# A change to a kernel

A Trainium2 kernel in raw Bass. Each change is traced through the code before it is run; then its result is given, and at the end why.

## The inputs

From the reference program:

~~~python
kernel_name = 'mk_macaron_d1_jaxref_r8_3621d6'
_drawn_inputs = setup_inputs
def setup_inputs(seed: int=0):
    np.random.seed(seed)
    _w = jnp.asarray
    def _L0_attn_setup():
        import jax, jax.numpy as jnp
        import numpy as np
        B, N, DE, H, DH = (2, 128, 128, 16, 64)
        DK = H * DH
        MIN_EXP = -30.0
        EPS = 0.0001
        key = jax.random.key(seed)
        ks = jax.random.split(key, 8)
        def g(i, shape, sc=1.0):
            return jax.random.normal(ks[i], shape, jnp.float32) * sc
        freqs = 10000.0 ** (-np.arange(DH // 2, dtype=np.float64) / (DH // 2))
        omega = jnp.asarray(np.tile(freqs[None, :], (H, 1)), jnp.float32)
        return {'x': g(0, (B, N, DE)), 'Wq': g(1, (DE, 2 * DK), 1.0 / np.sqrt(DE)), 'Wk': g(2, (DE, 2 * DK), 1.0 / np.sqrt(DE)), 'Wv': g(3, (DE, 2 * DK), 1.0 / np.sqrt(DE)), 'Wo': g(4, (2 * DK, DE), 1.0 / np.sqrt(2 * DK)), 'omega': omega, 'mu_raw': g(5, (H,)) - 2.0, 'sigma_raw': g(6, (H,)), 'eta_raw': jnp.ones((H,), jnp.float32), 'gamma_raw': jnp.ones((H,), jnp.float32), 'tau': jnp.ones((H,), jnp.float32), 'nu_raw': jnp.ones((H,), jnp.float32) * 4.0}
    _L0_attn_in = _L0_attn_setup()
    def _L0_ffn_setup():
        import jax, jax.numpy as jnp
        import numpy as np
        B, S, D = (4, 256, 128)
        E, K = (8, 2)
        H = 176
        key = jax.random.key(seed)
        kx, kr, k1, k2, k3 = jax.random.split(key, 5)
        s = 0.02
        return {'x': jax.random.normal(kx, (B, S, D), dtype=jnp.float32), 'w_router': jax.random.normal(kr, (E, D), dtype=jnp.float32) * s, 'w1': jax.random.normal(k1, (E, D, H), dtype=jnp.float32) * s, 'w2': jax.random.normal(k2, (E, H, D), dtype=jnp.float32) * s, 'w3': jax.random.normal(k3, (E, D, H), dtype=jnp.float32) * s}
    _L0_ffn_in = _L0_ffn_setup()
    _d = {'L0_attn_x': _L0_attn_in['x'], 'L0_attn_Wq': _L0_attn_in['Wq'], 'L0_attn_Wk': _L0_attn_in['Wk'], 'L0_attn_Wv': _L0_attn_in['Wv'], 'L0_attn_Wo': _L0_attn_in['Wo'], 'L0_attn_omega': _L0_attn_in['omega'], 'L0_attn_mu_raw': _L0_attn_in['mu_raw'], 'L0_attn_sigma_raw': _L0_attn_in['sigma_raw'], 'L0_attn_eta_raw': _L0_attn_in['eta_raw'], 'L0_attn_gamma_raw': _L0_attn_in['gamma_raw'], 'L0_attn_tau': _L0_attn_in['tau'], 'L0_attn_nu_raw': _L0_attn_in['nu_raw'], 'L0_ffn_w_router': _L0_ffn_in['w_router'], 'L0_ffn_w1': _L0_ffn_in['w1'], 'L0_ffn_w2': _L0_ffn_in['w2'], 'L0_ffn_w3': _L0_ffn_in['w3']}
    _x0 = _d['L0_attn_x']
    _d['L0_attn_x'] = jax.random.normal(jax.random.fold_in(jax.random.key(seed), 1), (8, 512, 128), dtype=_x0.dtype)
    del _x0
    return _d
def setup_inputs(seed=0):
    import zlib
    import numpy as np
    out = dict(_drawn_inputs(seed))
    spreads = {'L0_attn_eta_raw': (1.0, 0.6),
     'L0_attn_gamma_raw': (1.0, 0.6),
     'L0_attn_tau': (1.0, 0.2),
     'L0_attn_nu_raw': (4.0, 0.6)}
    factors = {'L0_ffn_w_router': 8.0, 'L0_ffn_w1': 8.0, 'L0_ffn_w2': 8.0, 'L0_ffn_w3': 8.0}
    for name, (base, spread) in spreads.items():
        noise = np.random.default_rng([zlib.crc32(name.encode()), seed]).standard_normal(out[name].shape)
        drawn = base * np.exp(spread * noise) if base else spread * noise
        out[name] = jnp.asarray(drawn.astype(out[name].dtype))
    for name, factor in factors.items():
        out[name] = (out[name] * factor).astype(out[name].dtype)
    return out
~~~

## The kernel

This version passes the check below. Parts that the changes do not touch are left out, as marked.

~~~python
from contextlib import ExitStack
import numpy as np
import concourse.bass as bass
from concourse import mybir
F32 = mybir.dt.float32
F32R = mybir.dt.float32r
ALU = mybir.AluOpType
ACT = mybir.ActivationFunctionType
AX = mybir.AxisListType
P = 128
D = 128
B, N = 8, 512
TILES = N // P
TT = B * TILES
H, DH = 16, 64
NE, FH = 8, 176
HC = NE * FH // P
LN_EPS = 1e-5
MU_EPS = 1e-4
MIN_EXP = -30.0
# ... lines 21 to 25 left out
SW = 1280
(NEG_MU, NEG_A, A_PLUS_B, LAM_SCALE, NEG_LN_NU, INV_COEF, COEF, NEG_NU_A, NEG_COEF, U_MIN) = range(10)
NPAR = 10
# ... lines 29 to 32 left out
def wait(eng, sem, value):
    if not (isinstance(value, int) and value <= 0):
        eng.wait_ge(sem, value)
def apart(eng, passed):
    eng.sem_inc(passed, 1)
def mm3(pe, out, lhs, rhs, start, stop):
    pe.matmul(out, lhs[1], rhs[0], start=start, stop=False)
    pe.matmul(out, lhs[0], rhs[1], start=False, stop=False)
    return pe.matmul(out, lhs[0], rhs[0], start=False, stop=stop)
# ... lines 42 to 44 left out
        self.wqk = args["wqk"]
# ... lines 46 to 59 left out
def dense_phase(nc, s, layer):
    first, last_phase = layer == 0, layer == 1
    tag = f"_d{layer}"
    with ExitStack() as ctx:
        sb = lambda name, shape, dt=F32: ctx.enter_context(nc.sbuf_tensor(name + tag, shape, dt))
        sem = lambda name: ctx.enter_context(nc.semaphore(name + tag))
# ... lines 66 to 74 left out
        GT = 3 * TILES
# ... lines 76 to 78 left out
        guw_done, silu_done, gated_done, hid_done, hi_done, lo_done = (sem(n) for n in (
            "guw_done", "silu_done", "gated_done", "hid_done", "hi_done", "lo_done"))
        y_slot, y_out, y_turned, x_done, stored = (sem(n) for n in (
            "y_slot", "y_out", "y_turned", "x_done", "stored"))
        var_done, ln_done, root_done, rstd_done, dve = (sem(n) for n in (
            "var_done", "ln_done", "root_done", "rstd_done", "dve"))
        xn_dve, xn_act, xt_done, xhi_done, xlo_done = (sem(n) for n in (
            "xn_dve", "xn_act", "xt_done", "xhi_done", "xlo_done"))
# ... lines 87 to 93 stand in the diff
            wo_raw = raw[:, H * P:2 * H * P].rearrange("p (h k) -> p h k", h=H)
            wr_raw = sb("wr_raw", [P, NE])
            head_in = sb("head_in", [P, 6, H])
            sc = sb("sc", [P, 16, 4 * H])
            stats = sb("stats", [P, TT, 6])
            wvT = sb("wvT", [P, N])
# ... lines 100 to 106 stand in the diff
                "sm_e", "sm_ln", "wr_hi", "wr_lo", "w13_hi", "w13_lo", "w2_hi", "w2_lo"))
            wv_t, wv_sb, wp_mm, wp_hi, wp_lo = (sem(n) for n in ("wv_t", "wv_sb", "wp_mm", "wp_hi", "wp_lo"))
            ang_done, turns_done, wrap_done, abs_done, cos_done, sin_done, trig_out = (sem(n) for n in (
                "ang_done", "turns_done", "wrap_done", "abs_done", "cos_done", "sin_done", "trig_out"))
            stats_raw = sem("stats_raw")
            x_in = [sem(f"x_in{q}") for q in range(4)]
        g_bank = (s.pS[:, 0:N], s.pQK[:, 0:N])
        u_bank = (s.pS[:, N:2 * N], s.pQK[:, N:2 * N])
        y_bank = (s.p6[:], s.p7[:])
        w_bank = (s.p5[:], s.pS[:, 2 * N:3 * N])
        SLOTS = B * HC
# ... lines 118 to 128 left out
        PIECES = ((0, 2), (2, 5), (5, HC))
# ... lines 130 to 134 left out
        def scratch(g):
            bank = w_bank[(1, 0, 1)[g]]
            n = (GROUPS[g][1] - GROUPS[g][0]) * TILES
            part = lambda lo: bank[:, lo * GT * NE:lo * GT * NE + n * NE].rearrange("p (t e) -> p t e", e=NE)
            return bank[:, 0:n * 2 * NE].rearrange("p (t a e) -> p t a e", a=2, e=NE), part(2), part(3), part(4)
        def at(table, e):
# ... lines 141 to 152 left out
        def _(sp):
            if first:
# ... lines 155 to 169 left out
                sp.dma_start(omega[:], s.omega).then_inc(angle_in, 16)
                sp.dma_start(t_row[:], s.t_row.partition_broadcast(P)).then_inc(angle_in, 16)
                sp.dma_start(s.dist[:], s.dist_d).then_inc(cst_in, 16)
                sp.dma_start(s.upper[:], s.upper_d).then_inc(cst_in, 16)
                sp.wait_ge(w13_lo, len(PIECES))
                sp.wait_ge(w2_lo, len(PIECES2))
                sp.dma_start(wv_raw, s.wv.rearrange("h d k -> d h k")).then_inc(wvo_in, 16)
                sp.dma_start(wo_raw, s.wo.rearrange("h d k -> d h k")).then_inc(wvo_in, 16)
# ... lines 178 to 188 stand in the diff
                    sp.dma_start(s.out.rearrange("b (i p) d -> p b i d", p=P)[:, c],
                                 s.x_sb[:, c * TILES:(c + 1) * TILES, :]).then_inc(stored, 16)
                sp.wait_ge(stored, 16 * B)
        @block.tensor
        def _(pe):
            def turn_x(j, bank):
                pe.wait_ge(xn_act, j + 1)
                if j < 2:
                    pe.wait_ge(xn_dve, j + 1)
                else:
                    pe.wait_ge(xlo_done, j)
                for q in range(TILES):
                    last = pe.transpose(bank[:, q * P:(q + 1) * P], xn[:, j % 2, q], s.ident[:])
                last.then_inc(xt_done, 1)
            def route(b):
                g = group_of(b)
                both = scratch(g)[0]
# ... lines 206 to 227 left out
            def products(e):
# ... lines 229 to 232 left out
                xT = (s.xT[0][:, toks], s.xT[1][:, toks])
# ... lines 234 to 279 left out
            for e in range(SLOTS):
# ... lines 281 to 293 left out
                if b is not None:
                    if b in (GROUPS[1][0] + 1, GROUPS[2][0] + 1):
                        pe.wait_ge(w_done, group_of(b) + 1)
# ... lines 297 to 301 left out
                if e + 2 < SLOTS:
                    products(e + 2)
                if e > 0:
# ... lines 305 to 316 stand in the diff
                par = e % 2
                a.wait_ge(guw_done, e + 1)
                wait(a, gated_done, e - 1)
                a.activation(silu[:, par], g_bank[par], ACT.Silu).then_inc(silu_done, 1)
            def copy_out(c):
                a.wait_ge(y_slot, (c + 1) * HC)
# ... lines 323 to 328 stand in the diff
                a.activation(root_y[:, tiles(b0, b1)], root_y[:, tiles(b0, b1)], ACT.Exp,
                             scale=-0.5).then_inc(root_done, 1)
            def normalise(j, q0, q1):
                b = j % B
                if q0 == 0:
                    wait(a, xt_done, j - 1)
                for q in range(q0, q1):
                    t = b * TILES + q
                    last = a.activation(xn[:, j % 2, q], s.x_sb[:, t, :], ACT.Identity,
                                        bias=shift[:, t:t + 1], scale=rstd[:, t:t + 1])
                if q1 == TILES:
                    last.then_inc(xn_act, 1)
            def high(j, bank):
                b = j % B
                a.wait_ge(xt_done, j + 1)
                a.activation(s.xT[0][:, b * N:(b + 1) * N], bank, ACT.Copy).then_inc(xhi_done, 1)
# ... lines 345 to 353 left out
            def weights_high(n):
                cols = slice(PIECES[n][0] * P, PIECES[n][1] * P)
                a.activation(s.w13[0][:].rearrange("p (a c) -> p a c", a=2)[:, :, cols], w13_raw[:, :, cols],
                             ACT.Copy).then_inc(w13_hi, 1)
            def down_high(n):
                cols = slice(PIECES2[n][0] * P, PIECES2[n][1] * P)
                a.activation(s.w2s[0][:, cols], w2_raw[:, cols], ACT.Copy).then_inc(w2_hi, 1)
            def angles(g):
                a.wait_ge(angle_in, 32)
                a.activation(angle[:, g], t_row[:], ACT.Identity, scale=omega[:, g:g + 1]).then_inc(ang_done, 1)
            def magnitude(g):
                a.wait_ge(wrap_done, 6 * (g + 1))
                a.activation(cos_t[:, g], angle[:, g], ACT.Abs).then_inc(abs_done, 1)
            def sine(g, out, scale):
                a.wait_ge(wrap_done, 6 * (g + 1))
                a.activation(out[:, g], angle[:, g], ACT.Sin, scale=scale).then_inc(sin_done, 1)
# ... lines 370 to 377 stand in the diff
                a.wait_ge(sm_e, 2)
                a.activation(sc[:, 4], sc[:, 3], ACT.Ln).then_inc(sm_ln, 1)
                a.wait_ge(sm_e, 3)
                a.activation(sc[:, 10, 0:H], sc[:, 8, 3 * H:4 * H], ACT.Ln).then_inc(sm_ln, 1)
                a.wait_ge(wr_in, 32)
                a.activation(s.wr[:, 0:NE], wr_raw[:], ACT.Copy).then_inc(wr_hi, 1)
                root(0, 0, 2)
            else:
                root(0, 0, B)
            a.wait_ge(rstd_done, 1)
# ... lines 388 to 402 left out
            for e in range(SLOTS):
# ... lines 404 to 426 left out
                if first and e == 72:
                    root(4, 3, 6)
                for j0, table in ((0, TURN_AT), (B, AGAIN_AT)):
                    b = at(table, e + 2)
                    if b is not None:
                        if first:
                            a.wait_ge(rstd_done, (2 if b < 5 else 3) if j0 == 0 else 4 + b // 3)
                        normalise(j0 + b, 0, TILES // 2)
# ... lines 435 to 440 stand in the diff
                    if e == (24, 43, 54, 66)[g]:
                        magnitude(g)
                    if e == (27, 44, 55, 70)[g]:
                        sine(g, sin_t, 1.0)
                    if e == (28, 46, 64, 71)[g]:
                        sine(g, nsin_t, -1.0)
                    if e == (29, 48, 65, 73)[g]:
                        cosine(g)
                if e - 1 in VALUE_AT:
                    a.wait_ge(wv_t, VALUE_AT.index(e - 1) + 1)
                    wait(a, wp_mm, VALUE_AT.index(e - 1))
                    a.activation(wvT[:], value_bank(VALUE_AT.index(e - 1)), ACT.Copy).then_inc(wv_sb, 1)
                if e - 2 in VALUE_AT:
# ... lines 454 to 467 stand in the diff
                cols = slice(PIECES[n][0] * P, PIECES[n][1] * P)
                halves = tuple(w[:].rearrange("p (a c) -> p a c", a=2)[:, :, cols] for w in s.w13)
                g.wait_ge(w13_hi, n + 1)
                g.tensor_tensor(halves[1], w13_raw[:, :, cols], halves[0].bitcast(F32),
                                ALU.subtract).then_inc(w13_lo, 1)
            def down_low(n):
                cols = slice(PIECES2[n][0] * P, PIECES2[n][1] * P)
                g.wait_ge(w2_hi, n + 1)
                g.tensor_tensor(s.w2s[1][:, cols], w2_raw[:, cols], s.w2s[0][:, cols].bitcast(F32),
                                ALU.subtract).then_inc(w2_lo, 1)
# ... lines 478 to 490 left out
        def _(v):
            count = [0]
            def step(ins):
                count[0] += 1
                ins.then_inc(dve, 1)
                v.wait_ge(dve, count[0])
            ts, tt, stt = v.tensor_scalar, v.tensor_tensor, v.scalar_tensor_tensor
# ... lines 498 to 507 left out
            def variance(b0, b1):
                ts(var[:, tiles(b0, b1)], s.mv[:, tiles(b0, b1), 1], LN_EPS, None, ALU.add).then_inc(var_done, 1)
            def refine(n, b0, b1, bank):
                at_ = tiles(b0, b1)
                size_ = (b1 - b0) * TILES
                t, mean = bank[:, N - 2 * size_:N - size_], bank[:, N - size_:N]
                v.wait_ge(root_done, n + 1)
                step(v.tensor_copy(t, root_y[:, at_]))
                step(tt(t, t, root_y[:, at_], ALU.mult))
                step(tt(t, t, var[:, at_], ALU.mult))
                step(ts(t, t, -0.5, 1.5, ALU.mult, ALU.add))
                step(tt(rstd[:, at_], t, root_y[:, at_], ALU.mult))
                step(ts(mean, s.mv[:, at_, 0], -1.0, None, ALU.mult))
                tt(shift[:, at_], mean, rstd[:, at_], ALU.mult).then_inc(rstd_done, 1)
            def normalise(j, q0, q1):
                b = j % B
                for q in range(q0, q1):
                    t = b * TILES + q
                    last = ts(xn[:, j % 2, q], s.x_sb[:, t, :], s.mv[:, t, 0:1], rstd[:, t:t + 1],
                              ALU.subtract, ALU.mult)
                last.then_inc(xn_dve, 1)
            def low(j, bank):
                b = j % B
                cols = slice(b * N, (b + 1) * N)
                v.wait_ge(xhi_done, j + 1)
                tt(s.xT[1][:, cols], bank, s.xT[0][:, cols].bitcast(F32), ALU.subtract).then_inc(xlo_done, 1)
# ... lines 534 to 537 left out
            def route_gap(g):
                n = size(g)
                both, logits, _, _ = scratch(g)
# ... lines 541 to 551 left out
            def route_first(g):
                n = size(g)
                _, logits, pick, _ = scratch(g)
                step(tt(pick, logits, wide(sm[:, 0, 0:n], n), ALU.is_equal))
            def route_rest(g):
                n = size(g)
                _, _, pick, rest = scratch(g)
                v.wait_ge(gap_done, g + 1)
                step(stt(rest, pick, -HIGHEST, gap[:, 0:n], ALU.mult, ALU.add))
            def route_second(g):
                n = size(g)
                _, _, _, rest = scratch(g)
                step(v.tensor_reduce(sm[:, 0, 0:n], rest, AX.X, ALU.max))
                step(tt(rest, rest, wide(sm[:, 0, 0:n], n), ALU.is_equal))
            def route_both(g):
                n = size(g)
                _, _, pick, rest = scratch(g)
                step(tt(pick, pick, second[:, 0:n], ALU.add))
            def route_weights(g):
                n = size(g)
                _, _, pick, _ = scratch(g)
# ... lines 573 to 592 left out
            def moments_out(c):
                v.wait_ge(x_done, c + 1)
                for t in range(c * TILES, (c + 1) * TILES):
                    last = v.bn_stats(stats[:, t, :], s.x_sb[:, t, :])
                last.then_inc(stats_raw, 1)
            def aggregate_out(c):
                aggregate_from = B + c + 1
                v.wait_ge(stats_raw, aggregate_from)
                for t in range(c * TILES, (c + 1) * TILES):
                    last = v.bn_aggr(s.mv[:, t, :], stats[:, t, :])
                step(last)
# ... lines 604 to 618 left out
            def softplus():
                raw = head_in[:, 1:5].rearrange("p a h -> p (a h)")
# ... lines 621 to 703 left out
            for e in range(SLOTS):
# ... lines 705 to 769 left out
                for g in range(4):
                    if e == (28, 40, 61, 72)[g]:
                        cols = slice(g * N, (g + 1) * N)
                        v.wait_ge(wp_hi, g + 1)
                        tt(s.wp[1][:, cols], value_bank(g), s.wp[0][:, cols].bitcast(F32), ALU.subtract).then_inc(wp_lo, 1)
                    for part in range(6):
                        if e == ((2, 6, 12, 19, 22, 23), (24, 29, 30, 31, 32, 33), (34, 35, 42, 44, 45, 53),
                                 (55, 56, 57, 63, 64, 65))[g][part]:
                            wrap(g, part)
# ... lines 779 to 782 left out
                if e == 68:
                    params_nu()
                if e == 74:
# ... lines 786 to 822 stand in the diff
        nmax = sb("nmax", [P, TILES])
# ... lines 824 to 841 stand in the diff
        def live(i, r):
            return not isinstance(i, int) or 0 <= i * 16 + r < PAIRS
        def parity(r):
# ... lines 845 to 847 left out
        FRONT, EXP, LN, LAM, MASK = 1, 2, 3, 4, 5
# ... lines 849 to 855 left out
        def _(sp):
            def load(i, off):
                h, par = i * 2 + off, off % 2
                wait(sp, S["w_lo"], h)
                apart(sp, S["sp_passed"])
                wait(sp, S["cos_done"], (h - 1) * B)
                apart(sp, S["sp_passed"])
                sp.dma_start(wqk_raw[:], s.wqk[h]).then_inc(S["w_in"], 16)
                for q, table in enumerate((1, 2, 2, 1)):
                    rows = slice(q * DH // 2, (q + 1) * DH // 2)
                    sp.dma_start(cos[par][rows, :], s.trig_d[0, h]).then_inc(trig_in[par], 16)
                    sp.dma_start(sin[par][rows, :], s.trig_d[table, h]).then_inc(trig_in[par], 16)
            def a_step(i, r):
                c = r + 2
                if live(i, c):
                    n = i * 16 + c
                    wait(sp, S["rot_done"], n)
                    apart(sp, S["sp_passed"])
                    wait(sp, S["bs_done"], n + 1)
                    sp.dma_start(crossed[0:DH, :], by_sin[DH:P, :]).then_inc(S["crossed_in"], 16)
# ... lines 876 to 882 stand in the diff
            def scores(i, r):
                n = i * 16 + r
                wait(pe, S["rot_done"], n + 1)
                wait(pe, S["trc_done"], n - 1)
                for I in ORDER:
                    last = pe.matmul(s.pS[:, span(I)], rot[:, I * P:(I + 1) * P], rot[:, N:N + (I + 1) * P],
                                     start=True, stop=True)
                last.then_inc(S["s_done"], 1)
            def norms(i, r):
                n = i * 16 + r
                wait(pe, S["sq_done"], n + 1)
                wait(pe, S["norm_done"], n)
                wait(pe, S["qn_done"], n)
                if live(i, r - 2) and parity(r - 2) == 0:
                    wait(pe, S["val_done"], values_made(i, r - 2))
                pe.matmul(s.p6[:], s.ones[:], squares[:, N:2 * N], start=True, stop=True).then_inc(S["kn_done"], 1)
                for I in range(TILES):
                    last = pe.matmul(s.p5[:, I:I + 1], squares[:, I * P:(I + 1) * P], s.ones[:, 0:1],
                                     start=True, stop=True)
                last.then_inc(S["q2_done"], 1)
            def project(i, r):
                n, par, b = i * 16 + r, parity(r), r % B
                if b == 0:
# ... lines 906 to 911 stand in the diff
                               (s.xT[0][:, toks], s.xT[1][:, toks]), True, True)
                last.then_inc(S["qk_done"], 1)
            def turn(i, r):
                n = i * 16 + r
                wait(pe, S["exp_done"], n + 1)
                if live(i, r + 1):
                    wait(pe, S["t_done"], n + 2)
                for col in range(0, SW, P):
                    last = pe.transpose(s.pS[:, col:col + P], z[:, col:col + P], s.ident[:])
                last.then_inc(S["tr_done"], 1)
            def values(i, r):
                b = r % B
                if live(i, r + 1):
                    wait(pe, S["qn_done"], i * 16 + r + 2)
                    wait(pe, S["norm_done"], i * 16 + r + 2)
                wo = tuple(w[:, bass.ds((i * 2 + r // B) * P, 2 * P)] for w in s.wp)
                for J in range(TILES):
# ... lines 929 to 936 stand in the diff
                val = val_even[r % B % 3] if parity(r) == 0 else val_odd[r % B]
                turned = probT[r % 2]
                for I in range(TILES):
                    for J in range(I + 1):
                        last = pe.matmul(s.p7[:, I * P:(I + 1) * P], turned[:, OFF[I] + J * P:OFF[I] + (J + 1) * P],
                                         val[:, J * P:(J + 1) * P], start=(J == 0), stop=(J == I))
                last.then_inc(S["av_done"], 1)
            def a_step(i, r):
                if live(i, r):
                    scores(i, r)
                if live(i, r + 1):
# ... lines 948 to 953 stand in the diff
                    values(i, r)
                if live(i, r - 2):
                    weigh(i, r - 2)
            steps(nc.tensor, a_step)
        @block.scalar
        def _(a):
            def build(part, i, off):
                h, par = i * 2 + off, off % 2
                if part == EXP:
                    a.wait_ge(S["w_in"], h * 16 + 16)
                    wait(a, S["qk_done"], (h - 1) * B)
                    a.activation(wqk[par][0][:], wqk_raw[:], ACT.Copy).then_inc(S["w_hi"], 1)
                    a.wait_ge(S["arg_done"], h + 1)
                    a.activation(decay[par][:], decay[par][:], ACT.Exp).then_inc(S["decay_done"], 1)
                elif part == LN:
                    a.wait_ge(S["decay_done"], h + 1)
                    a.activation(decay2[:], decay[par][:, span(TILES - 1)], ACT.Square).then_inc(S["decay2_done"], 1)
                    a.wait_ge(S["decay2_done"], h + 1)
                    wait(a, S["zred_done"], (h - 1) * B)
                    a.activation(lam[par][:], decay2[:], ACT.Ln, bias=hp[par][:, A_PLUS_B:A_PLUS_B + 1],
                                 scale=hp[par][:, NEG_A:NEG_A + 1]).then_inc(S["lnv_done"], 1)
# ... lines 975 to 982 left out
            def key_norms(i, r):
# ... lines 984 to 986 left out
                a.activation(knorm[:], s.p6[:], ACT.Identity,
                             bias=hp[par][:, NEG_NU_A:NEG_NU_A + 1]).then_inc(S["norm_done"], 1)
# ... lines 989 to 1004 left out
            def square(i, r):
                n = i * 16 + r
                wait(a, S["cos_done"], n + 1)
                wait(a, S["q2_done"], n)
                a.activation(squares[:], s.pQK[:], ACT.Square).then_inc(S["sq_done"], 1)
            def values_out(i, r):
                a.wait_ge(S["v_done"], values_made(i, r))
                if live(i, r - 3):
                    wait(a, S["av_done"], i * 16 + r - 2)
                for h, val in enumerate((val_even[r % B % 3], val_odd[r % B])):
# ... lines 1015 to 1031 stand in the diff
                if live(i, r + 2):
# ... lines 1033 to 1041 stand in the diff
            def build(i, off):
                h, par = i * 2 + off, off % 2
                g.wait_ge(S["lnv_done"], h + 1)
                apart(g, S["pool_passed"])
                g.tensor_scalar(lam[par][:], lam[par][:], hp[par][:, LAM_SCALE:LAM_SCALE + 1],
                                hp[par][:, NEG_LN_NU:NEG_LN_NU + 1], ALU.mult, ALU.add).then_inc(S["lam0_done"], 1)
            def rotate(i, r):
                n = i * 16 + r
                wait(g, S["cos_done"], n + 1)
                wait(g, S["crossed_in"], 32 * (n + 1))
                wait(g, S["s_done"], n)
                g.tensor_tensor(rot[:], by_cos[:], crossed[:], ALU.add).then_inc(S["rot_done"], 1)
            def spread(i, r):
                n, par = i * 16 + r, parity(r)
                wait(g, S["decay_done"], i * 2 + r // B + 1)
                wait(g, S["norm_done"], n + 1)
                wait(g, S["w_done"], n)
                for I in ORDER:
                    last = g.tensor_tensor(ek[:, span(I)], decay[par][:, span(I)], knorm[:, 0:(I + 1) * P], ALU.mult)
                last.then_inc(S["ek_done"], 1)
            def a_step(i, r):
                if live(i, r + 1):
                    rotate(i, r + 1)
# ... lines 1065 to 1071 stand in the diff
            def build_front(i, off):
                h, par = i * 2 + off, off % 2
                wait(v, S["norm_done"], (h - 1) * B)
                v.tensor_copy(hp[par][:], s.params[:, bass.ds(h, 1), :].rearrange("p a c -> p (a c)")).then_inc(S["hp_done"], 1)
                v.wait_ge(S["hp_done"], h + 1)
                v.tensor_scalar(decay[par][:], s.dist[:], hp[par][:, NEG_MU:NEG_MU + 1], MIN_EXP,
                                ALU.mult, ALU.max).then_inc(S["arg_done"], 1)
            def build_weights(i, off):
                h, par = i * 2 + off, off % 2
                v.wait_ge(S["w_hi"], h + 1)
                wait(v, S["qk_done"], (h - 1) * B)
                v.tensor_tensor(wqk[par][1][:], wqk_raw[:], wqk[par][0][:].bitcast(F32),
                                ALU.subtract).then_inc(S["w_lo"], 1)
            def build_back(i, off):
                h, par = i * 2 + off, off % 2
                v.wait_ge(S["lam0_done"], h + 1)
                diag = lam[par][:, near(0)]
                v.scalar_tensor_tensor(diag, s.upper[:], hp[par][:, INV_COEF:INV_COEF + 1], diag,
                                       ALU.mult, ALU.add).then_inc(S["lam_done"], 1)
# ... lines 1091 to 1106 left out
                v.scalar_tensor_tensor(s.pS[:, 0:SW], s.pS[:, 0:SW], -2.0, ek[:], ALU.mult, ALU.add).then_inc(S["w_done"], 1)
                wait(v, S["w_done"], n + 1)
                wait(v, S["zred_done"], n)
                v.tensor_tensor(u[:], s.pS[:, 0:SW], decay[par][:], ALU.mult).then_inc(S["t_done"], 1)
# ... lines 1111 to 1128 left out
            def moments(r, n):
# ... lines 1130 to 1133 left out
                last.then_inc(S["stat_done"], 1)
                v.wait_ge(S["stat_done"], n + 1 - (H - 1) * B)
                for I in range(TILES):
                    v.bn_aggr(s.mv[:, b * TILES + I, :], stats[:, I, :])
            def turn_parts(i, r):
                n, par = i * 16 + r, parity(r)
                wait(v, S["qk_done"], n + 1)
                wait(v, trig_in[par], (i + r // 16) * 128 + 128)
                wait(v, S["crossed_in"], 32 * n)
# ... lines 1143 to 1149 stand in the diff
                    distances(i, r)
                if live(i, r + 1):
                    query_norms(i, r + 1)
# ... lines 1153 to 1160 left out
                if building(FRONT, i, r):
                    build_front(i, building(FRONT, i, r))
                if building(LN, i, r):
# ... lines 1164 to 1172 stand in the diff
        sb = lambda name, shape, dt=F32: ctx.enter_context(nc.sbuf_tensor(name, shape, dt))
        ps = lambda name, shape: ctx.enter_context(nc.psum_tensor(name, shape, F32))
        s = Shared(args, out)
        s.trig_d = nc.dram_tensor("trig_d", [3, H, DH // 2, N], F32, kind="Internal").ap()
        s.x_sb = sb("x_sb", [P, TT, D])
        s.xT = [sb(f"xT_{h}", [P, B * N], F32R) for h in ("hi", "lo")]
        s.mv = sb("mv", [P, TT, 2])
        s.w13 = [sb(f"w13_{h}", [P, 2 * HC * P], F32R) for h in ("hi", "lo")]
        s.w2s = [sb(f"w2_{h}", [P, HC * P], F32R) for h in ("hi", "lo")]
        s.wr = sb("wr", [P, 2 * NE], F32R)
        s.wp = [sb(f"wp_{h}", [P, H * P], F32R) for h in ("hi", "lo")]
        s.params = sb("params", [P, H, NPAR])
        s.ident = sb("ident", [P, P])
        s.ones = sb("ones", [P, P])
        s.dist = sb("dist", [P, SW])
        s.upper = sb("upper", [P, P])
        s.prio = sb("prio", [P, NE])
        s.pS = ps("pS", [P, 3 * N])
# ... lines 1191 to 1196 stand in the diff
def kernel(**inputs):
    import concourse.bacc as bacc
    from concourse.bass_utils import run_bass_kernel_spmd
    a = {k[3:]: np.asarray(v) for k, v in inputs.items()}
    c = np.ascontiguousarray
    def heads(w):
        return w.reshape(D, 2, H, DH).transpose(2, 0, 1, 3).reshape(H, D, 2 * DH)
    row, col = np.arange(P)[:, None], np.arange(N)[None, :]
    dist = np.zeros((P, SW), np.float32)
# ... lines 1206 to 1233 left out
~~~

## The check

Each version is built for the chip and then run in the instruction-level simulator with its race detector on. The run must end, and the outputs must be finite and agree with the reference within bounds. A version can fail by a data race, a semaphore race, a deadlock, NaN or inf, wrong values, a read of memory that it has not written, or a refusal by the build. The simulator fills memory that was never written with NaN and refuses most reads of bytes that still belong to an earlier tile. The race detector takes semaphore waits and drains, with what follows from them, as order. Queue order serves between TensorE's matmuls and transposes, except in the row-tile case below; on another engine it does not order a compute instruction's write after an earlier compute instruction's read, whatever the distance. It also counts as data races, when nothing orders them, two engines on one PSUM bank and 32-partition quadrant, reads included; two matmuls from different row tiles of one tiling mode into one bank and quadrant; and two Pool instructions in which different Q7 cores both read or both write the same 16 partitions, the cores being counted from each operand's start partition. A wait on an engine's compute instruction covers its earlier compute instructions. Most reads of SBUF or PSUM bytes last written under another tensor's name are refused, padding included.

## Change 1, to the kernel above

~~~diff
--- before.py
+++ after.py
@@ -87,7 +87,7 @@
         logit_done, gap_done, exp_done, w_done, wexp_dve, wexp_act, wb_done = (sem(n) for n in (
             "logit_done", "gap_done", "exp_done", "w_done", "wexp_dve", "wexp_act", "wb_done"))
         if first:
-            raw = sb("raw", [P, 3 * HC * P])
+            raw = s.early[:, 0:3 * HC * P]
             w13_raw = raw[:, 0:2 * HC * P].rearrange("p (a c) -> p a c", a=2)
             w2_raw = raw[:, 2 * HC * P:3 * HC * P]
             wv_raw = raw[:, 0:H * P].rearrange("p (h k) -> p h k", h=H)
@@ -100,7 +100,9 @@
             omega = sb("omega", [P, 4])
             t_row = sb("t_row", [P, N])
             half_pi = sb("half_pi", [P, 1])
-            angle, cos_t, sin_t, nsin_t = (sb(n, [P, 4, N]) for n in ("angle", "cos_t", "sin_t", "nsin_t"))
+            angle, cos_t, sin_t, nsin_t = (
+                s.early[:, 3 * HC * P + k * 4 * N:3 * HC * P + (k + 1) * 4 * N].rearrange("p (g t) -> p g t", g=4)
+                for k in range(4))
             head_sem, wr_in, ident_in, w13_in, w2_in, angle_in, cst_in, wvo_in = (sem(n) for n in (
                 "head_sem", "wr_in", "ident_in", "w13_in", "w2_in", "angle_in", "cst_in", "wvo_in"))
             sm_e, sm_ln, wr_hi, wr_lo, w13_hi, w13_lo, w2_hi, w2_lo = (sem(n) for n in (
@@ -178,11 +180,21 @@
                 sp.wait_ge(cst_in, 32)
                 heads = lambda k: s.trig_d[k].rearrange("(g q) d t -> (q d) g t", q=4)
                 sp.wait_ge(cos_done, 4)
-                sp.dma_start(heads(0), cos_t[:]).then_inc(trig_out, 16)
+                sp.dma_start(heads(0), cos_t).then_inc(trig_out, 16)
                 sp.wait_ge(sin_done, 8)
-                sp.dma_start(heads(1), sin_t[:]).then_inc(trig_out, 16)
-                sp.dma_start(heads(2), nsin_t[:]).then_inc(trig_out, 16)
+                sp.dma_start(heads(1), sin_t).then_inc(trig_out, 16)
+                sp.dma_start(heads(2), nsin_t).then_inc(trig_out, 16)
                 sp.wait_ge(trig_out, 48)
+                sp.wait_ge(wp_lo, 4)
+                sp.dma_start(s.wqk_raw, s.wqk[0]).then_inc(s.S["w_in"], 16)
+                for q, table in enumerate((1, 2, 2, 1)):
+                    rows = slice(q * DH // 2, (q + 1) * DH // 2)
+                    sp.dma_start(s.cos0[rows, :], s.trig_d[0, 0]).then_inc(s.S["trig_in0"], 16)
+                    sp.dma_start(s.sin0[rows, :], s.trig_d[table, 0]).then_inc(s.S["trig_in0"], 16)
+                sp.wait_ge(s.S["bs_done"], 1)
+                sp.dma_start(s.crossed[0:DH, :], s.by_sin[DH:P, :]).then_inc(s.S["crossed_in"], 16)
+                sp.dma_start(s.crossed[DH:P, :], s.by_sin[0:DH, :]).then_inc(s.S["crossed_in"], 16)
+                sp.wait_ge(s.S["crossed_in"], 32)
             else:
                 for c in range(B):
                     sp.wait_ge(x_done, c + 1)
@@ -305,12 +317,17 @@
                     down(e - 1)
                 if c > 0 and k == TURN:
                     turn_y(c - 1)
+            if first:
+                pe.wait_ge(gated_done, SLOTS)
+                pe.wait_ge(xlo_done, B + 1)
+                pe.wait_ge(s.S["w_hi"], 1)
+                pe.wait_ge(s.S["w_lo"], 1)
+                for j in range(2):
+                    last = mm3(pe, s.pQK[:, j * N:(j + 1) * N], tuple(h[:, j * P:(j + 1) * P] for h in s.wqk0),
+                               (s.xT[0][:, 0:N], s.xT[1][:, 0:N]), True, True)
+                last.then_inc(s.S["qk_done"], 1)
             down(SLOTS - 1)
             turn_y(B - 1)
-            if first:
-                pe.wait_ge(hid_done, SLOTS)
-                turn_x(B + 6, w_bank[0])
-                turn_x(B + 7, w_bank[1])
         @block.scalar
         def _(a):
             def do_silu(e):
@@ -323,6 +340,7 @@
                 wait(a, y_turned, c)
                 a.activation(yT[:], y_bank[c % 2], ACT.Copy, scale=0.5).then_inc(y_out, 1)
             def root(n, b0, b1):
+                nc.scalar.preload_act_table_set("natural_log_exp_and_others")
                 a.wait_ge(var_done, n + 1)
                 a.activation(root_y[:, tiles(b0, b1)], var[:, tiles(b0, b1)], ACT.Ln).then_inc(ln_done, 1)
                 a.wait_ge(ln_done, n + 1)
@@ -370,8 +388,8 @@
             def cosine(g):
                 a.wait_ge(abs_done, g + 1)
                 a.activation(cos_t[:, g], cos_t[:, g], ACT.Sin, bias=half_pi[:], scale=-1.0).then_inc(cos_done, 1)
-            nc.scalar.preload_act_table_set("natural_log_exp_and_others")
             if first:
+                nc.scalar.preload_act_table_set("natural_log_exp_and_others")
                 a.wait_ge(sm_e, 1)
                 a.activation(sc[:, 0, 0:H], head_in[:, 0], ACT.Exp, scale=-1.0).then_inc(sm_ln, 1)
                 a.activation(sc[:, 2], sc[:, 1], ACT.Exp, scale=-1.0).then_inc(sm_ln, 1)
@@ -435,6 +453,9 @@
                     b = at(table, e + 1)
                     if b is not None:
                         normalise(j0 + b, TILES // 2, TILES)
+                if first and e == 83:
+                    a.wait_ge(s.S["w_in"], 16)
+                    a.activation(s.wqk0[0], s.wqk_raw, ACT.Copy).then_inc(s.S["w_hi"], 1)
                 for g in range(4 if first else 0):
                     if e == (0, 1, 3, 12)[g]:
                         angles(g)
@@ -454,14 +475,14 @@
                     g = VALUE_AT.index(e - 2)
                     a.wait_ge(wp_mm, g + 1)
                     a.activation(s.wp[0][:, g * N:(g + 1) * N], value_bank(g), ACT.Copy).then_inc(wp_hi, 1)
+            if first:
+                nc.scalar.preload_act_table_set("natural_log_exp_and_others")
+                a.wait_ge(s.S["arg_done"], 1)
+                a.activation(s.decay0, s.decay0, ACT.Exp).then_inc(s.S["decay_done"], 1)
             copy_out(B - 1)
             if first:
-                root(5, 6, B)
-                a.wait_ge(rstd_done, 6)
-                normalise(B + 6, 0, TILES)
-                normalise(B + 7, 0, TILES)
-                high(B + 6, w_bank[0])
-                high(B + 7, w_bank[1])
+                a.wait_ge(s.S["cos_done"], 1)
+                a.activation(s.squares, s.pQK[:], ACT.Square).then_inc(s.S["sq_done"], 1)
         @block.gpsimd
         def _(g):
             def weights_low(n):
@@ -786,37 +807,37 @@
                     params_coef()
                 if e == 75:
                     params_lam()
+                if e == 77:
+                    step(v.tensor_copy(s.hp0, s.params[:, 0, :]))
+                if e == 78:
+                    ts(s.decay0, s.dist[:], s.hp0[:, NEG_MU:NEG_MU + 1], MIN_EXP, ALU.mult,
+                       ALU.max).then_inc(s.S["arg_done"], 1)
+                if e == 85:
+                    v.wait_ge(s.S["w_hi"], 1)
+                    tt(s.wqk0[1], s.wqk_raw, s.wqk0[0].bitcast(F32), ALU.subtract).then_inc(s.S["w_lo"], 1)
+            if first:
+                two = lambda t: t.rearrange("p (a t) -> p a t", a=2)
+                both = lambda t: t.unsqueeze(1).broadcast_to([P, 2, N])
+                v.wait_ge(s.S["trig_in0"], 128)
+                v.wait_ge(s.S["qk_done"], 1)
+                tt(two(s.by_sin), two(s.pQK[:]), both(s.sin0), ALU.mult).then_inc(s.S["bs_done"], 1)
+                tt(two(s.by_cos), two(s.pQK[:]), both(s.cos0), ALU.mult).then_inc(s.S["cos_done"], 1)
             add_out(B - 1)
-            if first:
-                moments_out(B - 1)
-                aggregate_out(B - 1)
-                variance(6, B)
-                refine(5, 6, B, y_bank[0])
-                low(B + 6, w_bank[0])
-                low(B + 7, w_bank[1])
 def attention_phase(nc, s):
     PAIRS = H * B
     with ExitStack() as ctx:
         sb = lambda name, shape, dt=F32: ctx.enter_context(nc.sbuf_tensor(name, shape, dt))
         sem = lambda name: ctx.enter_context(nc.semaphore(name))
-        decay = [sb(f"decay{k}", [P, SW]) for k in range(2)]
-        decay2 = sb("decay2", [P, N])
-        lam = [sb(f"lam{k}", [P, N]) for k in range(2)]
-        cos = [sb(f"cos{k}", [P, N]) for k in range(2)]
-        sin = [sb(f"sin{k}", [P, N]) for k in range(2)]
-        hp = [sb(f"hp{k}", [P, NPAR]) for k in range(2)]
-        wqk_raw = sb("wqk_raw", [P, 2 * P])
-        wqk = [[sb(f"wqk_{half}{k}", [P, 2 * P], F32R) for half in ("hi", "lo")] for k in range(2)]
-        by_cos = sb("by_cos", [P, 2 * N])
-        by_sin = sb("by_sin", [P, 2 * N])
-        crossed = sb("crossed", [P, 2 * N])
-        squares = sb("squares", [P, 2 * N])
-        rot = sb("rot", [P, 2 * N])
-        knorm = sb("knorm", [P, N])
+        decay = (s.decay0, sb("decay1", [P, SW]))
+        lam = (s.lam0, sb("lam1", [P, N]))
+        cos = (s.cos0, sb("cos1", [P, N]))
+        sin = (s.sin0, sb("sin1", [P, N]))
+        hp = (s.hp0, sb("hp1", [P, NPAR]))
+        wqk = (s.wqk0, [sb(f"wqk1_{half}", [P, 2 * P], F32R) for half in ("hi", "lo")])
+        decay2, wqk_raw, by_cos, by_sin, crossed = s.decay2, s.wqk_raw, s.by_cos, s.by_sin, s.crossed
+        squares, rot, knorm, u, z = s.squares, s.rot, s.knorm, s.u, s.z
         qnorm = sb("qnorm", [P, 2, TILES])
         ek = sb("ek", [P, SW])
-        u = sb("u", [P, SW])
-        z = sb("z", [P, SW])
         probT = [sb(f"probT{k}", [P, SW]) for k in range(2)]
         val_even = [sb(f"val_even{k}", [P, N]) for k in range(3)]
         val_odd = [sb(f"val_odd{b}", [P, N]) for b in range(B)]
@@ -824,18 +845,17 @@
         rsum = sb("rsum", [P, 4, TILES])
         rinv = sb("rinv", [P, 4, TILES])
         stats = sb("stats_at", [P, TILES, 6])
-        names = ("w_in trig_in0 trig_in1 w_hi w_lo hp_done arg_done decay_done decay2_done lnv_done lam0_done "
-                 "lam_done qk_done bs_done crossed_in cos_done sq_done rot_done norm_done q2_done qn_done kn_done "
-                 "ek_done s_done w_done t_done relu_done ln_done zred_done exp_done v_done "
-                 "val_done tr_done trc_done av_done rinv_done acc_done stat_done dve_passed pool_passed sp_passed")
-        S = {n: sem(n) for n in names.split()}
+        S = s.S
         trig_in = (S["trig_in0"], S["trig_in1"])
         block = ctx.enter_context(nc.Block())
         both = lambda t: t[:].unsqueeze(1).broadcast_to([P, 2, N])
         two = lambda t: t.rearrange("p (a t) -> p a t", a=2)
         span = lambda I: slice(OFF[I], OFF[I] + (I + 1) * P)
         near = lambda I: slice((TILES - 1 - I) * P, N)
-        FIRST, STEPS, TAIL = -2, 2 * B, 5
+        LATE = slice(6 * TILES, 8 * TILES)
+        late_xn = (val_odd[6], val_odd[7])
+        scratch = s.p7[:, N - 4 * TILES:N - 2 * TILES], s.p7[:, N - 2 * TILES:N]
+        FIRST, STEPS, TAIL = -1, 2 * B, 5
         def steps(eng, a_step):
             for r in range(FIRST, PAIRS + TAIL):
                 a_step(max(r, 0) // STEPS, r - max(r, 0) // STEPS * STEPS)
@@ -876,7 +896,6 @@
                     sp.dma_start(crossed[DH:P, :], by_sin[0:DH, :]).then_inc(S["crossed_in"], 16)
                 if building(FRONT, i, r):
                     load(i, building(FRONT, i, r))
-            load(0, 0)
             steps(nc.sync, a_step)
         @block.tensor
         def _(pe):
@@ -906,6 +925,8 @@
                     wait(pe, S["w_hi"], i * 2 + r // B + 1)
                     wait(pe, S["w_lo"], i * 2 + r // B + 1)
                 wait(pe, S["sq_done"], n)
+                if n in (6, 7):
+                    pe.wait_ge(S["late_lo"], n - 5)
                 toks = slice(b * N, (b + 1) * N)
                 for j in range(2):
                     last = mm3(pe, s.pQK[:, j * N:(j + 1) * N], tuple(w[:, j * P:(j + 1) * P] for w in wqk[par]),
@@ -929,8 +950,16 @@
                     t = slice((b * TILES + J) * P, (b * TILES + J + 1) * P)
                     last = mm3(pe, s.pV[:, 2 * J * P:2 * (J + 1) * P], (s.xT[0][:, t], s.xT[1][:, t]), wo, True, True)
                 last.then_inc(S["v_done"], 1)
+            def turn_x(j):
+                pe.wait_ge(S["late_xn"], j + 1)
+                wait(pe, S["late_lo"], j)
+                for q in range(TILES):
+                    last = pe.transpose(s.p7[:, q * P:(q + 1) * P], late_xn[j][:, q * P:(q + 1) * P], s.ident[:])
+                last.then_inc(S["late_xt"], 1)
             def weigh(i, r):
                 n = i * 16 + r
+                if n == 0:
+                    pe.wait_ge(S["late_lo"], 2)
                 wait(pe, S["trc_done"], n + 1)
                 wait(pe, S["acc_done"], n)
                 wait(pe, S["val_done"], values_made(i, r))
@@ -948,6 +977,8 @@
                     norms(i, r + 1)
                 if live(i, r + 2):
                     project(i, r + 2)
+                if i == 0 and r in (0, 1):
+                    turn_x(r)
                 if live(i, r - 1):
                     turn(i, r - 1)
                 if live(i, r) and parity(r) == 0:
@@ -1015,17 +1046,39 @@
                     last = a.activation(val[:].rearrange("p (j d) -> p j d", j=TILES),
                                         s.pV[:].rearrange("p (j h d) -> p h j d", j=TILES, h=2)[:, h], ACT.Copy)
                 last.then_inc(S["val_done"], 1)
+            def late_root():
+                a.wait_ge(S["late_var"], 1)
+                a.activation(s.late_root, s.late_var, ACT.Ln).then_inc(S["late_ln"], 1)
+                a.wait_ge(S["late_ln"], 1)
+                a.activation(s.late_root, s.late_root, ACT.Exp, scale=-0.5).then_inc(S["late_root"], 1)
+            def late_normalise(j):
+                a.wait_ge(S["late_rstd"], 1)
+                for q in range(TILES):
+                    k = j * TILES + q
+                    last = a.activation(late_xn[j][:, q * P:(q + 1) * P], s.x_sb[:, 6 * TILES + k, :], ACT.Identity,
+                                        bias=s.late_shift[:, k:k + 1], scale=s.late_rstd[:, k:k + 1])
+                last.then_inc(S["late_xn"], 1)
+            def late_high(j):
+                a.wait_ge(S["late_xt"], j + 1)
+                a.activation(s.xT[0][:, (6 + j) * N:(7 + j) * N], s.p7[:], ACT.Copy).then_inc(S["late_hi"], 1)
             def a_step(i, r):
                 if live(i, r - 1):
                     soften(i, r - 1)
                 if live(i, r + 1):
                     key_norms(i, r + 1)
+                if i == 0 and r == -1:
+                    build(LN, 0, 0)
+                if i == 0 and r == 0:
+                    late_normalise(0)
+                    late_normalise(1)
                 if live(i, r):
                     clamp(i, r)
                 if live(i, r - 1):
                     turned_out(i, r - 1)
                 if live(i, r):
                     logs(i, r)
+                if i == 0 and r in (0, 1):
+                    late_high(r)
                 for part in (EXP, LN):
                     if building(part, i, r):
                         build(part, i, building(part, i, r))
@@ -1033,9 +1086,8 @@
                     square(i, r + 2)
                 if live(i, r) and parity(r) == 0:
                     values_out(i, r)
-            nc.scalar.preload_act_table_set("natural_log_exp_and_others")
-            for part in (EXP, LN):
-                build(part, 0, 0)
+                if i == 0 and r == -1:
+                    late_root()
             steps(nc.scalar, a_step)
         @block.gpsimd
         def _(g):
@@ -1065,7 +1117,8 @@
                     spread(i, r + 1)
                 if building(LAM, i, r):
                     build(i, building(LAM, i, r))
-            build(0, 0)
+                if i == 0 and r == -1:
+                    build(0, 0)
             steps(nc.gpsimd, a_step)
         @block.vector
         def _(v):
@@ -1143,7 +1196,39 @@
                 v.tensor_tensor(two(by_sin[:]), two(s.pQK[:]), both(sin[par]), ALU.mult).then_inc(S["bs_done"], 1)
                 wait(v, S["rot_done"], n)
                 v.tensor_tensor(two(by_cos[:]), two(s.pQK[:]), both(cos[par]), ALU.mult).then_inc(S["cos_done"], 1)
+            def late_moments():
+                for I in range(TILES):
+                    last = v.bn_stats(stats[:, I, :], s.x_sb[:, 7 * TILES + I, :])
+                last.then_inc(S["late_stat"], 1)
+                v.wait_ge(S["late_stat"], 1)
+                for I in range(TILES):
+                    last = v.bn_aggr(s.mv[:, 7 * TILES + I, :], stats[:, I, :])
+                last.then_inc(S["late_mv"], 1)
+                v.wait_ge(S["late_mv"], 1)
+                v.tensor_scalar(s.late_var, s.mv[:, LATE, 1], LN_EPS, None, ALU.add).then_inc(S["late_var"], 1)
+            def late_refine():
+                t, mean = scratch
+                v.wait_ge(S["late_root"], 1)
+                v.tensor_copy(t, s.late_root).then_inc(S["late_step"], 1)
+                v.wait_ge(S["late_step"], 1)
+                v.tensor_tensor(t, t, s.late_root, ALU.mult).then_inc(S["late_step"], 1)
+                v.wait_ge(S["late_step"], 2)
+                v.tensor_tensor(t, t, s.late_var, ALU.mult).then_inc(S["late_step"], 1)
+                v.wait_ge(S["late_step"], 3)
+                v.tensor_scalar(t, t, -0.5, 1.5, ALU.mult, ALU.add).then_inc(S["late_step"], 1)
+                v.wait_ge(S["late_step"], 4)
+                v.tensor_tensor(s.late_rstd, t, s.late_root, ALU.mult).then_inc(S["late_step"], 1)
+                v.tensor_scalar(mean, s.mv[:, LATE, 0], -1.0, None, ALU.mult).then_inc(S["late_step"], 1)
+                v.wait_ge(S["late_step"], 6)
+                v.tensor_tensor(s.late_shift, mean, s.late_rstd, ALU.mult).then_inc(S["late_rstd"], 1)
+            def late_low(j):
+                cols = slice((6 + j) * N, (7 + j) * N)
+                v.wait_ge(S["late_hi"], j + 1)
+                v.tensor_tensor(s.xT[1][:, cols], s.p7[:], s.xT[0][:, cols].bitcast(F32),
+                                ALU.subtract).then_inc(S["late_lo"], 1)
             def a_step(i, r):
+                if i == 0 and r == 0:
+                    late_refine()
                 if live(i, r - 1):
                     peaks(i, r - 1)
                 if live(i, r):
@@ -1164,9 +1249,12 @@
                     build_weights(i, building(LN, i, r))
                 if building(MASK, i, r):
                     build_back(i, building(MASK, i, r))
-            build_front(0, 0)
-            build_weights(0, 0)
-            build_back(0, 0)
+                if i == 0 and r == -1:
+                    late_moments()
+                if i == 0 and r == 0:
+                    build_back(0, 0)
+                if i == 0 and r in (0, 1):
+                    late_low(r)
             steps(nc.vector, a_step)
 def program(nc, args, out):
     with ExitStack() as ctx:
@@ -1191,6 +1279,25 @@
         s.pQK = ps("pQK", [P, 2 * N])
         s.pV = ps("pV", [P, 2 * N])
         s.p5, s.p6, s.p7 = s.pV[:, 0:N], s.pV[:, N:2 * N], ps("p7", [P, N])
+        s.early = sb("early", [P, 3 * HC * P + 16 * N])
+        at = [0]
+        def part(n):
+            at[0] += n
+            return s.early[:, at[0] - n:at[0]]
+        s.decay0, s.decay2, s.lam0, s.cos0, s.sin0 = part(SW), part(N), part(N), part(N), part(N)
+        s.wqk_raw = part(2 * P)
+        s.wqk0 = [sb(f"wqk0_{h}", [P, 2 * P], F32R)[:] for h in ("hi", "lo")]
+        s.hp0 = part(NPAR)
+        s.late_var, s.late_root, s.late_rstd, s.late_shift = (part(2 * TILES) for _ in range(4))
+        at[0] = 3 * HC * P
+        s.by_sin, s.by_cos, s.crossed, s.squares, s.rot = (part(2 * N) for _ in range(5))
+        s.u, s.z, s.knorm = part(SW), part(SW), part(N)
+        names = ("w_in trig_in0 trig_in1 w_hi w_lo hp_done arg_done decay_done decay2_done lnv_done lam0_done "
+                 "lam_done qk_done bs_done crossed_in cos_done sq_done rot_done norm_done q2_done qn_done kn_done "
+                 "ek_done s_done w_done t_done relu_done ln_done zred_done exp_done v_done "
+                 "val_done tr_done trc_done av_done rinv_done acc_done stat_done dve_passed pool_passed sp_passed "
+                 "late_stat late_mv late_var late_ln late_root late_rstd late_step late_xn late_xt late_hi late_lo")
+        s.S = {n: ctx.enter_context(nc.semaphore(n)) for n in names.split()}
         dense_phase(nc, s, 0)
         attention_phase(nc, s)
         dense_phase(nc, s, 1)
~~~

### Trace

1. Hunks in order.
 - Dense set-up: `raw` and `angle, cos_t, sin_t, nsin_t` become views of `s.early`.
 - Sync: the trig stores lose `[:]`; loads of `wqk_raw`, `cos0`, `sin0` and the first `crossed` pair are added, on `S["w_in"]`, `S["trig_in0"]`, `S["crossed_in"]`.
 - Tensor: the last two `turn_x` are replaced by projection 0 into `pQK`.
 - Scalar: table preloads move; the split of `wqk0`, `Exp` of `decay0` and `Square` into `squares` are added; normalise/high of B+6 and B+7 are removed.
 - Vector: `hp0`, `decay0`, `wqk0[1]`, `by_sin`, `by_cos` are produced; the tail refinement is removed.
 - Attention: buffers come from `s`, `FIRST` becomes -1, the head-0 prologues go, and `late_*` work is added on `p7`, `val_odd[6]`, `val_odd[7]`, `mv`, `xT`.
 - Program: `early`, `wqk0`, and 52 semaphores in `s.S`.

2. Layout of `early`. HC = 8*176/128 = 11, so 3*HC*P = 4224 words and 16N = 8192 words.
 - First area: 1280 + 4*512 + 256 + 10 + 4*8 = 3626, below 4224.
 - Second area: 5*1024 + 1280 + 1280 + 512 = 8192, an exact fit.
 - Everything is one tensor, so a view read under another view's label is still the same tensor name.

3. Space in attention, in bytes.
 - Persistent: x_sb 16384, xT 32768, mv 256, w13 22528, w2s 11264, wr 64, wp 16384, params 640, ident 512, ones 512, dist 5120, upper 512, prio 32, which is 106976. Adding early 49664 and wqk0 2048 gives 158688.
 - Phase: decay1 5120, lam1/cos1/sin1 6144, hp1 40, wqk1 2048, qnorm 32, ek 5120, probT 10240, val_even 6144, val_odd 16384, and nmax, rsum, rinv, stats 240, which is 51512.
 - The sum is 210200. The Trainium skill's SBUF page gives about 208 KiB usable, which is 212992. Some 2.8 KB remain for padding and for the one unprinted declaration between `nmax` and `rsum`. Nothing printed exceeds the limit.

4. Does writing `early` early overwrite weights still in use?
 - `decay0` (words 0 to 1279) lies over `wv_raw`. The vector queue writes it at e == 78, after `v.wait_ge(wp_hi, g + 1)` with g = 3 at e == 72. That wait follows ACT's wait on `wp_mm` 4, and so the PE use of the raw weights.
 - `wqk_raw`, `cos0` and `sin0` are loaded after `sp.wait_ge(wp_lo, 4)`.
 - `by_sin` and `by_cos` lie over `angle`, and `squares` over `cos_t`. The vector multiply waits for `trig_in0` 128. Sync issues those loads after `trig_out` 48, itself after `cos_done` 4 and `sin_done` 8. ACT's `Square` waits `cos_done` 1 in `s.S`, which inherits that order. Ordered.

5. Projection 0 in the dense block writes both `pQK` banks, which are `g_bank[1]` and `u_bank[1]`. `pe.wait_ge(gated_done, SLOTS)` covers the readers of all 88 slots. `xlo_done` B+1 supplies batch 0's halves; `w_hi` and `w_lo` come at e = 83 and e = 85. Neither of those needs the projection, so no cycle forms there. `copy_out(B - 1)` needs `down(87)`, which PE issues after the projection without waiting for ACT's tail.

6. `p7` in attention. Vector's scratch at columns 496 to 511 ends with `late_rstd`. ACT waits for that before `late_xn`, and PE waits for `late_xn` before transposing into `p7`. `late_high` waits `late_xt`, `late_low` waits `late_hi`, `turn_x(1)` waits `late_lo` 1, and `weigh` for n == 0 waits `late_lo` 2. Each vector instruction there has one PSUM tensor input, which the PSUM page permits. `project` for n = 6 and 7 waits `late_lo` 1 and 2. `val_odd[6]` is overwritten much later by ACT, after ACT itself waited `late_xt`. This closes.

7. Counts of `s.S` semaphores at the handover, since head 0's prologue no longer runs in attention. The attention waits use absolute counts per head h or step n, so each removed increment needs a substitute.
 - `w_in`: 16, and head 1 waits 32. Matches.
 - `trig_in0`: 4*2*16 = 128. Matches.
 - `w_hi`, `w_lo`, `arg_done`, `decay_done`: one each. Match.
 - `qk_done`, `bs_done`, `cos_done`, `sq_done`: one each; `crossed_in`: 32. With `FIRST` at -1 the first new item is n = 1. Match.
 - `decay2_done`, `lnv_done`: `build(LN, 0, 0)` still runs at r == -1. `lam0_done`: Pool's `build(0, 0)` at r == -1. `lam_done`: `build_back(0, 0)` at r == 0. Match.
 - `hp_done`: the removed `build_front(0, 0)` held `.then_inc(S["hp_done"], 1)`. Its replacement is `step(v.tensor_copy(s.hp0, s.params[:, 0, :]))`.

8. Does the replacement raise `hp_done`? `step` does `ins.then_inc(dve, 1)` and `v.wait_ge(dve, count[0])`, where `dve` is the dense phase's own semaphore. No other added line names `hp_done`. After dense its value is therefore 0, and the `decay0` instruction raises only `arg_done`.

9. Head 1 by hand. `building(FRONT, i, r)` is tested for truth, so `off` is at least 1, and the first call has i = 0, off = 1, h = 1. The copy into `hp[1]` raises `hp_done` from 0 to 1. The next line is `v.wait_ge(S["hp_done"], h + 1)`, which asks for 2. The only increment known is this copy, once per head. The next one, for head 2, is behind this wait on the same vector queue. In the passing version, head 0 gave 1 and head 1 gave 2. Here the count stays one short for ever.

10. Could the hang be avoided by an unprinted increment? The old count was exact, one per head, and every changed line is printed. A further hidden increment would have made the old wait pass before the copy it guards. The printed lines leave the vector queue stopped at head 1, and `decay[1]` is never produced.

11. Forecast. The most intricate accesses, the `p7` handover and the reuse of `early`, are ordered by the waits in steps 4 and 6. The `hp_done` shortfall is certain on every schedule: the vector queue should stop at `build_front` for head 1, and the other engines should then wait on it. The tight space sum is the main alternative. A deadlock is expected.

Verdict before the run: it deadlocks (chance of passing: 3 in 100).

### Result

The version deadlocked.

~~~text
DeadlockException: Deadlock detected!
simulate(): machine quiescent with 15 timeline(s) still parked — deadlock:
  Core 0: DVE waits for an instruction of its own.
  Core 0: DVE is stuck at I-16192 (TensorScalarPtr, kernel.py:1130): hp_done (Sem105) is 1 and must be >= 2. DVE I-16450 (TensorCopy, kernel.py:1128) would add 1, but comes 199 instructions after this wait, on the same engine; 13 more instructions would add to it.
  Core 0: PE is stuck at I-4549 (EventSemaphore, just before kernel.py:941): exp_done (Sem129) is 1 and must be >= 2. ACT I-11374 (Activation, kernel.py:1011) would add 1, but comes 3 instructions after I-11371, where ACT is stuck; 126 more instructions would add to it.
  Core 0: SP is stuck at I-3620 (DMACopy, kernel.py:895): bs_done (Sem113) is 4 and must be >= 5. DVE I-16216 (TensorTensor, kernel.py:1196) would add 1, b
~~~

## Trying a fix

Steps 7 to 10 of the trace found this fault. DVE's line, I-16192, is the head 1 wait `v.wait_ge(S["hp_done"], h + 1)`: count 1, need 2. The increment lost from head 0 belongs on its copy in the dense block. PE's exp_done and SP's cut bs_done line are downstream stalls.

~~~diff
--- before.py
+++ after.py
@@ -809,6 +809,7 @@
                     params_lam()
                 if e == 77:
-                    step(v.tensor_copy(s.hp0, s.params[:, 0, :]))
+                    v.tensor_copy(s.hp0, s.params[:, 0, :]).then_inc(s.S["hp_done"], 1)
                 if e == 78:
+                    v.wait_ge(s.S["hp_done"], 1)
                     ts(s.decay0, s.dist[:], s.hp0[:, NEG_MU:NEG_MU + 1], MIN_EXP, ALU.mult,
                        ALU.max).then_inc(s.S["arg_done"], 1)
~~~

The head 0 copy now raises `hp_done` to 1, so head 1's copy brings the 2 its wait asks for, and every later head stays exact. The wait for 1 at e == 78 still orders `hp0` before the `decay0` instruction, replacing the wait inside `step`. No space or semaphore is added. The remaining risk is a fault behind the old stop, in the reuse of `early` buffers by head 2 or in the last dense phase, neither of which has run. Chance of passing: 77 in 100.

The patched version passed the check.

The run confirms the cause and the count: with the increment back, heads 1 to 15 and the last dense phase finish and the outputs agree; the patched version was not run on a chip. The patch cures the fault and gives up nothing of the change. The wait at `e == 78` keeps the order that `step` gave, though no run tested it alone. No other place to mend shows.

## Why change 1 failed

The rule comes from the code: `v.wait_ge(S["hp_done"], h + 1)` counts one increment per head, from head 0 on. Before the change `build_front(0, 0)` gave the first one, so each head's wait was met by its own copy.

A chip would hang as well (not run): the vector queue is strict FIFO by the Trainium skill's PSUM page, and its debugging page lists unsatisfiable semaphore waits as a cause of hangs.

The trace in hindsight. The forecast was right, and by the real cause. Steps 7 to 9 decided it.

Step 3 is false in "the one unprinted declaration between `nmax` and `rsum`": there are none, since the diff's next hunk starts with `rsum`, on the line after `nmax`. Its sum of 210200 bytes stands, about 2,600 below the limit of about 212,800.

The patched version keeps the layout, the `p7` handover and the reuse of `early`, so the doubts of steps 3 to 6 are settled for the checker. Step 4 rested on unprinted lines for what raises `wp_mm`. Two sentences are too strong, without effect on the verdict. In step 6, "has one PSUM tensor input" should be at most one: the copy into `t` and the `tensor_scalar` into `mean` read SBUF alone. In step 8, "No other added line names `hp_done`" overlooks the added list `names`, which declares the semaphore but raises nothing.

To carry over. When a prologue is moved to another phase and later waits use absolute counts, list each increment in the removed block and find its replacement on the same semaphore; a helper such as `step` may raise a different one.
